# A change to a kernel

A Trainium2 kernel in raw Bass. Each change is traced through the code before it is run; then its result is given, and at the end why.

## The inputs

From the reference program:

~~~python
kernel_name = 'mk_prb_d1_jaxref_r8_a50ee6'
~~~

The reference program's inputs, by name, type and shape:

~~~text
L0_attn_x: float32 [4, 512, 128]
L0_attn_ln1_g: float32 [128]
L0_attn_ln1_b: float32 [128]
L0_attn_ln2_g: float32 [128]
L0_attn_ln2_b: float32 [128]
L0_attn_W_qkv: float32 [128, 384]
L0_attn_W_O: float32 [128, 128]
L0_attn_b_O: float32 [128]
L0_attn_W_ug: float32 [128, 256]
L0_attn_b_ug: float32 [256]
L0_attn_B_w: float32 [128, 128]
L0_attn_A: float32 [128]
L0_attn_C_w: float32 [128, 128]
L0_attn_mlp_W1: float32 [128, 512]
L0_attn_mlp_b1: float32 [512]
L0_attn_mlp_W2: float32 [512, 128]
L0_attn_mlp_b2: float32 [128]
L0_ffn_router_ln_w: float32 [128]
L0_ffn_router_ln_b: float32 [128]
L0_ffn_router_w: float32 [128, 8]
L0_ffn_router_b: float32 [8]
L0_ffn_exp_ln_w: float32 [8, 128]
L0_ffn_exp_ln_b: float32 [8, 128]
L0_ffn_w1: float32 [8, 128, 512]
L0_ffn_b1: float32 [8, 512]
L0_ffn_w2: float32 [8, 512, 128]
L0_ffn_b2: float32 [8, 128]
L0_ffn_out_ln_w: float32 [128]
L0_ffn_out_ln_b: float32 [128]
~~~

## The kernel

This version passes the check below. Parts that the changes do not touch are left out, as marked.

~~~python
from contextlib import ExitStack
import numpy as np
import concourse.bass as bass
from concourse import mybir
ALU = mybir.AluOpType
ACT = mybir.ActivationFunctionType
F32 = mybir.dt.float32
BF16 = mybir.dt.bfloat16
I32 = mybir.dt.int32
U32 = mybir.dt.uint32
AX_X = mybir.AxisListType.X
P = 128
D = 128
NB, SEQ = 4, 512
T = NB * SEQ // P
TB = SEQ // P
H, DH = 16, 8
HG = 4
W = 32
NBLK = SEQ // W
NCH = NBLK // 2
E, FF, K = 8, 512, 2
FC = FF // P
NT = (NB * SEQ * K) // P + E - 1
MB = NB * SEQ // P
EPS = 1e-5
NEG = -1e30
C_ID = 0
C_TRI = C_ID + P
C_HEAD = C_TRI + P
C_BLK = C_HEAD + H
C_MASK = C_BLK + W
C_RESET = C_MASK + 4 * W
C_IE = C_RESET + E * T
C_J = C_IE + E
C_TI = C_J + MB
C_SEL = C_TI + NT
C_ONE = C_SEL + 1
C_N = C_ONE + E
V_G1, V_B1, V_G2, V_B2, V_BU, V_A, V_RW, V_RB = range(8)
V_M1 = 8
V_N = V_M1 + FC
K_W1 = 0
K_W2 = K_W1 + FF
K_EW = K_W2 + FC * D
K_EB = K_EW + 1
K_B1 = K_EB + 1
K_B2 = K_B1 + FC
K_N = K_B2 + D
R_G, R_O, R_M2, R_OB = 0, D, 2 * D, 3 * D
R_N = 4 * D
QR = 32
RP = 3 * QR
RING = 4
STEPS = 16
LEAD = 7
MAGIC = 0x5F3759DF
def constants():
    c = np.zeros((P, C_N), np.float32)
    p = np.arange(P)
    c[:, C_ID:C_ID + P] = np.eye(P)
    c[:, C_TRI:C_TRI + P] = p[:, None] < p[None, :]
    c[:, C_HEAD:C_HEAD + H] = p[:, None] // DH == np.arange(H)[None, :]
    c[:, C_BLK:C_BLK + W] = p[:, None] // W == np.arange(W)[None, :] // DH
    q, k = p[:, None] % W, np.arange(2 * W)[None, :]
    band = (k > q) & (k <= q + W)
    c[:, C_MASK:C_MASK + 2 * W] = np.where(band & (k >= W), 0.0, NEG)
    c[:, C_MASK + 2 * W:C_MASK + 4 * W] = np.where(band, 0.0, NEG)
    c[:, C_RESET:C_RESET + E * T] = np.arange(E * T)[None, :] % T != 0
    c[:, C_IE:C_IE + E] = np.arange(E)
    c[:, C_J:C_J + MB] = np.arange(MB) * P
    c[:, C_TI:C_TI + NT] = np.arange(NT)
    c[:, C_ONE:C_ONE + E] = 1.0
    c[:, C_SEL] = p % QR == 0
    return c
def program(nc, x_d, const_d, vec_d, row_d, wqkv_d, wo_d, wug_d, bw_d, cw_d, m1_d, m2_d,
            rw_d, rb_d, pk_d, ow_d, out_d):
    xs_d = nc.dram_tensor("sorted_rows", (NT * P, D), F32).ap()
    es_d = nc.dram_tensor("expert_rows", (NT * P, D), F32).ap()
    mm = nc.tensor.matmul
    ctx = ExitStack()
    with ctx:
        def sb(name, shape, dt=F32):
            return ctx.enter_context(nc.sbuf_tensor(name, shape, dt))
        def bank(name):
            return ctx.enter_context(nc.psum_tensor(name, [P, 512], F32))
        def sem(name):
            return ctx.enter_context(nc.semaphore(name))
        const = sb("const", [P, C_N])
        vec = sb("vec", [P, V_N])
        rowp = sb("rowp", [RP, R_N], BF16)
# ... lines 92 to 97 left out
        m1 = sb("m1", [P, FF])
        m2 = sb("m2", [P, FC, D])
        rw = sb("rw", [P, E])
        rb = sb("rb", [P, E])
        ow = sb("ow", [P, D])
        wdrive = sb("wdrive", [P, D])
        identb = sb("identb", [P, P], BF16)
        maskb = sb("maskb", [P, 4 * W], BF16)
        ones = sb("ones", [P, P])
        zeros = sb("zeros", [P, D])
        half = sb("half", [P, T // 2])
        ident = const[:, C_ID:C_ID + P]
        x = sb("x", [P, T, D])
        xn = sb("xn", [P, T, D])
        xhat = sb("xhat", [P, T, D])
        xn1T = sb("xn1T", [P, T * P])
        acc = xhat
        st = sb("st", [P, T, 6])
        lnt = sb("lnt", [P, 12, T])
        topf = sb("topf", [P, K, T])
        gw = sb("gw", [P, 4, T])
        blocks = sb("blocks", [P, 4, E])
        slots = sb("slots", [P, K, T])
        sloti = sb("sloti", [P, K, T], I32)
        tcmp = sb("tcmp", [1, NT, E])
        texpf = sb("texpf", [1, 2, NT])
        texp = sb("texp", [1, NT], I32)
        xa = sb("xa", [P, SEQ])
        qT = sb("qT", [P, SEQ])
# ... lines 127 to 139 left out
        yS = sb("yS", [P, SEQ])
        mix = sb("mix", [P, 3, SEQ])
        x2 = sb("x2", [P, SEQ])
        st2 = sb("st2", [P, TB, 6])
        ln2 = sb("ln2", [P, 8, TB])
        hh = sb("hh", [P, SEQ])
        hT = sb("hT", [P, SEQ])
        gT = sb("gT", [P, FC, SEQ])
        rowf = sc[0:RP, 0, 0:R_N]
        ET = E * T
        early = gT[:, :, :].rearrange("p c n -> p (c n)")
        logit = early[:, 0:ET].rearrange("p (t e) -> p t e", e=E)
        top = early[:, ET:2 * ET].rearrange("p (t e) -> p t e", e=8)
        topi = early[:, 2 * ET:3 * ET].bitcast(U32).rearrange("p (t e) -> p t e", e=8)
        pick = early[:, 3 * ET:5 * ET].rearrange("p (k e t) -> p k e t", k=K, e=E)
        picks, tot, incl, base = (early[:, n * ET:(n + 1) * ET] for n in range(5, 9))
        slotf = early[:, 9 * ET:11 * ET].rearrange("p (k e t) -> p k e t", k=K, e=E)
        cmpj = early[:, 11 * ET:11 * ET + E * MB].rearrange("p (e j) -> p e j", e=E)
        xg = sb("xg", [P, RING, D])
        pk = sb("pk", [P, RING * K_N])
        xeT = sb("xeT", [P, 2, P])
        heT = sb("heT", [P, 2, FF])
        eo = sb("eo", [P, RING, D])
        rowsk = pk[:, 0:K * T * D].rearrange("p (k t d) -> p k t d", k=K, t=T)
        comb = sb("comb", [P, T, D])
        st3 = sb("st3", [P, T // 2, 6])
        ln3 = sb("ln3", [P, 4, T // 2])
        rstd3 = sb("rstd3", [P, T])
        GA, GB, GC = bank("GA"), bank("GB"), bank("GC")
        S = [bank("S0"), bank("S1")]
        OV, XT, EO = bank("OV"), bank("XT"), bank("EO")
        XT4 = [GA, GB, S[0], S[1]]
        x_in = [sem(f"x_in{b}") for b in range(NB)]
        w_in = sem("w_in")
        wm_in = sem("wm_in")
        wo_in = sem("wo_in")
        xs_zero = sem("xs_zero")
        zero_set = sem("zero_set")
        scattered = sem("scattered")
        row_in = [sem(f"row_in{n}") for n in range(RING)]
        pk_in = [sem(f"pk_in{n}") for n in range(RING)]
        row_out = [sem(f"row_out{n}") for n in range(RING)]
        gathered = [sem(f"gathered{b}") for b in range(NB)]
        texp_ready = sem("texp_ready")
        stored = sem("stored")
        pool_const = sem("pool_const")
        xa_ready = sem("xa_ready")
        dve = sem("dve_chain")
        comb_chain = sem("comb_chain")
        dve_setup = sem("dve_setup")
        xh_ready = sem("xh_ready")
        pe_xT = sem("pe_xT")
        act_xT = sem("act_xT")
# ... lines 193 to 203 left out
        slots_ready = sem("slots_ready")
# ... lines 205 to 213 left out
        pe_xeT, dve_xeT, pe_he, act_he, pe_eo, dve_eo = (
            sem("pe_xeT"), sem("dve_xeT"), sem("pe_he"), sem("act_he"), sem("pe_eo"), sem("dve_eo"))
        var3_ready, rstd3_ready, out_ready = sem("var3_ready"), sem("rstd3_ready"), sem("out_ready")
        block = ctx.enter_context(nc.Block())
        def tok3(ap):
            return ap.rearrange("p (t d) -> p t d", d=D)
        def chain(eng, count):
            def link(ins):
                count[0] += 1
                ins.then_inc(dve, 1)
                eng.wait_ge(dve, count[0])
            return link
        def after(t, k):
            return t[0], t[1] + k
        def tile(t):
            return t[0] * RING + t[1]
        def turn_of(t):
            return t[0] + t[1] // RING
        def exists(t):
            return not isinstance(t[0], int) or 0 <= tile(t) < NT
        def need(eng, semaphore, value):
            if not isinstance(value, int) or value > 0:
                eng.wait_ge(semaphore, value)
        def spread(b):
            heads = [(m, g) for m in range(4) for g in range(HG)]
            n = 4 if isinstance(b, int) and b == 0 else 10
            return heads[:n], heads[n:]
        def sequences(eng, attend, step, start=lambda n: None, end=lambda n: None):
            first = LEAD - 2
            attend(0, lambda n: step((0, n - STEPS + first)) if n >= STEPS - LEAD else start(n))
            with eng.Fori(1, NB - 1) as b:
                attend(b, lambda n: step(((b - 1) * (STEPS // RING), first + n)))
            drain = NT - first - (NB - 2) * STEPS
            attend(NB - 1, lambda n: step((0, NT - drain + n)) if n < drain else end(n))
        @block.sync
        def _(sp):
            for b in range(NB):
                sp.dma_start(x[:, b * TB:(b + 1) * TB, :], x_d[b].rearrange("(t p) d -> p t d", p=P)
                             ).then_inc(x_in[b], 16)
            for dst, src in ((const[:, :], const_d), (vec[:, :], vec_d), (rw[:, :], rw_d),
                             (rb[:, :], rb_d.unsqueeze(0).to_broadcast([P, E]))):
                sp.dma_start(dst, src).then_inc(w_in, 16)
            for dst, src in ((wqkv[:, :], wqkv_d), (wug[:, :], wug_d), (bw[:, :], bw_d), (rowf, row_d)):
                sp.dma_start(dst, src).then_inc(wm_in, 16)
            for dst, src in ((wo[:, :], wo_d), (cw[:, :], cw_d), (m1[:, :], m1_d),
                             (m2[:, :, :], m2_d.rearrange("(c p) d -> p c d", p=P)),
                             (ow[:, :], ow_d.unsqueeze(0).to_broadcast([P, D]))):
                sp.dma_start(dst, src).then_inc(wo_in, 16)
            sp.wait_ge(zero_set, 1)
            sp.dma_start(xs_d.rearrange("(n p) d -> p n d", p=P),
                         zeros[:, :].unsqueeze(1).to_broadcast([P, NT, D])).then_inc(xs_zero, 16)
            def load_packet(t):
                u = t[1] % RING
                need(sp, dve_eo, tile(t) - RING + 1)
                e = sp.value_load(texp[0:1, bass.ds(tile(t), 1)], min_val=0, max_val=E - 1)
                sp.dma_start(pk[:, u * K_N:(u + 1) * K_N], pk_d[bass.ds(e, 1)].rearrange("a p n -> p (a n)")
                             ).then_inc(pk_in[u], 16)
            def load_rows(t):
                u = t[1] % RING
                need(sp, pe_xeT, tile(t) - RING + 1)
                sp.dma_start(xg[:, u, :], xs_d[bass.ds(tile(t) * P, P), :]).then_inc(row_in[u], 16)
            def store(t):
                sp.wait_ge(dve_eo, tile(t) + 1)
                sp.dma_start(es_d[bass.ds(tile(t) * P, P), :], eo[:, t[1] % RING, :]
                             ).then_inc(row_out[t[1] % RING], 16)
            sp.wait_ge(texp_ready, 1)
            for n in range(RING):
                load_packet((0, n))
            sp.wait_ge(scattered, 16 * K * T)
            for n in range(RING):
                load_rows((0, n))
            quads = (NT - RING) // RING
            with sp.Fori(0, quads) as j:
                for u in range(RING):
                    load_rows((j, u + RING))
                    load_packet((j, u + RING))
                    store((j, u))
            for n in range(quads * RING, NT):
                if n + RING < NT:
                    load_rows((0, n + RING))
                    load_packet((0, n + RING))
                store((0, n))
            for b in range(NB):
                sp.wait_ge(out_ready, b + 1)
                sp.dma_start(out_d[b].rearrange("(t p) d -> p t d", p=P), comb[:, b * TB:(b + 1) * TB, :]
                             ).then_inc(stored, 16)
            sp.wait_ge(stored, 16 * NB)
        @block.gpsimd
        def _(pool):
            pool.memset(zeros[:, :], 0.0).then_inc(zero_set, 1)
            pool.memset(half[:, :], -0.5).then_inc(pool_const, 1)
            pool.memset(ones[:, :], 1.0).then_inc(pool_const, 1)
            pool.memset(kx[:, :, :, 0:W], 0.0).then_inc(pool_const, 1)
            pool.wait_ge(pool_const, 3)
            pool.wait_ge(slots_ready, 1)
            pool.wait_ge(xs_zero, 16)
            pool.wait_ge(xh_ready, NB)
            for k in range(K):
                for t in range(T):
                    pool.indirect_dma_start(xs_d, bass.IndirectOffsetOnAxis(ap=sloti[:, k, t:t + 1], axis=0),
                                            xhat[:, t, :], None).then_inc(scattered, 16)
            def norm2(b):
                pool.wait_ge(var_ready, b + 1)
                pool.tensor_tensor(ln2[:, 4, :], ln2[:, 3, :], half[:, 0:TB], ALU.pow).then_inc(rstd_ready, 1)
            with pool.Fori(0, NB - 1) as b:
                norm2(b)
            for u in range(RING):
                pool.wait_ge(row_out[u], 16 * ((NT - 1 - u) // RING + 1))
            for b in range(NB):
                if b == NB - 1:
                    norm2(NB - 1)
                for t in range(TB * b, TB * b + TB):
                    for k in range(K):
                        pool.indirect_dma_start(rowsk[:, k, t, :], None, es_d,
                                                bass.IndirectOffsetOnAxis(ap=sloti[:, k, t:t + 1], axis=0)
                                                ).then_inc(gathered[b], 16)
            for h in range(2):
                pool.wait_ge(var3_ready, h + 1)
                pool.tensor_tensor(rstd3[:, h * T // 2:(h + 1) * T // 2], ln3[:, 3, :], half[:, :], ALU.pow
                                   ).then_inc(rstd3_ready, 1)
        @block.scalar
        def _(act):
            def norm(tiles):
                for t in tiles:
                    ins = act.activation(xn[:, t, :], x[:, t, :], ACT.Identity, scale=lnt[:, 5, t:t + 1],
                                         bias=lnt[:, 10, t:t + 1])
                ins.then_inc(norm1, 1)
            act.wait_ge(nmr_ready, 1)
            norm(range(T // 4))
            act.wait_ge(w_in, 64)
            for b in range(NB):
                act.wait_ge(pe_xT, b + 1)
                if b >= 2:
# ... lines 347 to 349 left out
                act.activation(xa[:, :] if b == 0 else xn1T[:, b * SEQ:(b + 1) * SEQ], XT4[b][:, :], ACT.Identity,
                               scale=vec[:, V_G1:V_G1 + 1], bias=vec[:, V_B1:V_B1 + 1]
                               ).then_inc(xa_ready if b == 0 else act_xn, 1)
            norm(range(T // 4, T))
            def start(n):
                if n == 1:
                    act.wait_ge(diff_ready, 1)
                    act.activation(gw[:, 2, :], gw[:, 3, :], ACT.Exp).then_inc(diff_exp, 1)
            act.sem_inc(act_gelu, FC)
            act.sem_inc(act_y, 1)
            act.wait_ge(pool_const, 3)
            def attend(b, beside):
                act.wait_ge(pe_q, b + 1)
                act.activation(qT[:, :], GA[:, :], ACT.Identity, scale=float(DH) ** -0.5).then_inc(act_q, 1)
                act.wait_ge(pe_k, b + 1)
                act.wait_ge(dve_kx, b + 1)
                need(act, act_kx, b)
                act.activation(kT[:, :], GB[:, :], ACT.Identity).then_inc(act_k, 1)
                beside(0)
                act.wait_ge(pe_drive, b + 1)
                act.wait_ge(dve_scan, b + 1)
                act.activation(drive[:, :], GC[:, :], ACT.Identity, bias=vec[:, V_BU:V_BU + 1]).then_inc(act_drive, 1)
                act.wait_ge(act_k, b + 1)
                act.wait_ge(pe_scores, NCH * b + NCH)
                mine = spread(b)[1]
                for i, (m, g) in enumerate(mine):
                    ins = act.activation(kx[:, m, g, W:], kT[:, :], ACT.Identity,
                                         scale=const[:, C_HEAD + 4 * g + m:C_HEAD + 4 * g + m + 1])
                    if i == len(mine) - 3:
                        beside(1)
                ins.then_inc(act_kx, 1)
                act.wait_ge(pe_gate, b + 2)
                act.activation(gate[:, :], GB[:, :], ACT.Tanh, scale=0.5).then_inc(act_gate, 1)
                beside(2)
                beside(3)
                for c in range(NCH):
                    act.wait_ge(dve_sub, NCH * b + c + 3)
                    act.wait_ge(dve_pT, NCH * b + c + 1)
                    act.activation(pr[:, c % 2, :], sc[:, c % 2, :], ACT.Exp).then_inc(act_exp, 1)
                act.wait_ge(pe_y, b + 1)
                act.activation(yS[:, :], GA[:, :], ACT.Identity).then_inc(act_y, 1)
                for n in range(4, 9):
                    beside(n)
                act.wait_ge(pe_hT, b + 1)
                act.activation(hT[:, :], GB[:, :], ACT.Identity, scale=vec[:, V_G2:V_G2 + 1],
                               bias=vec[:, V_B2:V_B2 + 1]).then_inc(act_hT, 1)
                beside(9)
                act.wait_ge(pe_mlp2, b + 1)
                for c in range(FC):
                    act.wait_ge(pe_mlp1, FC * b + c + 1)
                    act.activation(gT[:, c, :], [GA, GB, GC, GA][c][:, :], ACT.Gelu,
                                   bias=vec[:, V_M1 + c:V_M1 + c + 1]).then_inc(act_gelu, 1)
                for n in range(10, STEPS):
                    beside(n)
            def gelu(t):
                u, i = t[1] % 2, tile(t)
                act.wait_ge(pe_he, i + 1)
                need(act, pe_eo, i - 1)
                b1 = (t[1] % RING) * K_N + K_B1
                for c in range(FC):
                    ins = act.activation(heT[:, u, c * P:(c + 1) * P], S[u][:, c * P:(c + 1) * P], ACT.Gelu,
                                         bias=pk[:, b1 + c:b1 + c + 1])
                ins.then_inc(act_he, 1)
            def step(t):
                if exists(after(t, 1)):
                    gelu(after(t, 1))
            def weigh(h):
                for b in range(2 * h, 2 * h + 2):
                    act.wait_ge(gathered[b], 16 * K * TB)
                for t in range(h * T // 2, (h + 1) * T // 2):
                    ins = act.activation(comb[:, t, :], rowsk[:, 0, t, :], ACT.Identity, scale=gw[:, 0, t:t + 1])
                ins.then_inc(act_weigh, 1)
            def end(n):
                if n == 6:
                    act.wait_ge(gates, 3)
                    weigh(0)
            sequences(act, attend, step, start=start, end=end)
            weigh(1)
        @block.tensor
        def _(pe):
            pe.wait_ge(w_in, 64)
            def turn(b):
                pe.wait_ge(xh_ready, b + 1)
                for t in range(TB):
                    last = nc.tensor.transpose(XT4[b][:, t * P:(t + 1) * P],
                                               xhat[:, b * TB + t, :], ident)
                last.then_inc(pe_xT, 1)
            def route(b):
                pe.wait_ge(act_xT, b + 1)
                for t in range(TB):
                    n = b * TB + t
                    last = mm(GC[:, n * E:(n + 1) * E], xrT[:, b % 2, t * P:(t + 1) * P], rw[:, :],
                              start=True, stop=True)
                last.then_inc(pe_logit, 1)
            turn(0)
            for b in range(NB):
# ... lines 446 to 448 left out
            def start(n):
                if n == 0:
                    pe.wait_ge(picks_ready, 1)
                    pe.wait_ge(pool_const, 3)
                    mm(XT[:, 0:ET], const[:, C_TRI:C_TRI + P], picks, start=True, stop=True)
                    mm(EO[:, 0:ET], ones[:, :], picks, start=True, stop=True).then_inc(pe_rank, 1)
            pe.sem_inc(pe_scores, NCH)
            pe.sem_inc(pe_gate, 1)
# ... lines 457 to 461 left out
            def bias_row(out, at):
                mm(out, sel0[:, :], rowp[:, at:at + D].unsqueeze(1).to_broadcast([RP, TB, D]),
                   start=True, stop=False, skip_group_check=True)
            def sums(out, h):
                q, k = slice(h * SEQ // 2, (h + 1) * SEQ // 2), slice(h * NBLK // 2, (h + 1) * NBLK // 2)
                for s in range(2):
                    for g in range(HG):
                        last = mm(out[g * W:(g + 1) * W, q], const[:, C_BLK:C_BLK + W], pT[:, k, g, s, :],
                                  start=(s == 0), stop=(s == 1), skip_group_check=True)
                last.then_inc(pe_den, 1)
            def per_tile(out, lhs, rhs, h=None):
                for t in range(TB) if h is None else range(h * TB // 2, (h + 1) * TB // 2):
                    last = mm(out[:, t * P:(t + 1) * P], lhs[:, t * P:(t + 1) * P], rhs, start=False,
                              stop=(t == TB - 1), skip_group_check=True)
                return last
            def pv(kb, first):
                n = 2 if kb + 1 < NBLK else 1
                lo = pT[:, kb, 0, 1, :]
                for g in range(HG):
                    rhs = bass.AP(lo.tensor, lo.offset + g * 2 * W, [list(lo.ap[0]), [HG * 2 * W - W, n], [1, W]])
                    last = mm(OV[g * W:(g + 1) * W, kb * W:(kb + n) * W], vx[:, kb, g * W:(g + 1) * W], rhs,
                              start=first, stop=(kb == NBLK - 1), skip_group_check=True)
                return last
            def attend(b, beside):
                pe.wait_ge(xa_ready, b + 1)
                pe.wait_ge(act_gelu, FC * b + 4)
                mm(GA[:, :], wqkv[:, 0:D], xa[:, :], start=True, stop=True).then_inc(pe_q, 1)
                mm(GB[:, :], wqkv[:, D:2 * D], xa[:, :], start=True, stop=True).then_inc(pe_k, 1)
                beside(0)
                mm(GC[:, :], wdrive[:, :], xa[:, :], start=True, stop=True).then_inc(pe_drive, 1)
                pe.wait_ge(act_q, b + 1)
                wv = wqkv[:, 2 * D:3 * D].rearrange("p (g m d) -> p g m d", g=HG, m=4)
                for kb in range(NBLK):
                    for m in range(4):
                        last = mm(GA[m * W:(m + 1) * W, kb * W:(kb + 1) * W], xa[:, kb * W:(kb + 1) * W],
                                  wv[:, :, m, :], start=True, stop=True)
                last.then_inc(pe_v, 1)
                pe.wait_ge(act_k, b + 1)
                bias_row(GB[:, :], R_G)
                per_tile(GB, xa, wug[:, D:2 * D]).then_inc(pe_gate, 1)
                for n in range(1, 4):
                    beside(n)
                pe.wait_ge(dve_kx, b + 2)
                pe.wait_ge(act_kx, b + 1)
                if isinstance(b, int) and b == 0:
                    pe.wait_ge(act_xn, NB - 1)
                    pe.wait_ge(wo_in, 16 * 5)
                else:
                    pe.wait_ge(act_he, NT if isinstance(b, int) else (b - 1) * STEPS + LEAD - 2 + 5)
                for c in range(NCH + 3):
                    if c < NCH:
                        pe.wait_ge(dve_sub, NCH * b + c + 1)
                        m0 = maskb[:, 0:4 * W].rearrange("p (a k) -> p a k", a=2).unsqueeze(2).to_broadcast([P, 2, HG, 2 * W]) \
                            if c == 0 else maskb[:, 2 * W:4 * W].unsqueeze(1).to_broadcast([P, 2 * HG, 2 * W])
                        mm(S[c % 2][:, :], identb[:, :], m0, start=True, stop=False, skip_group_check=True)
                        for k in range(2):
                            j = 2 * c + k
                            for m in range(4):
                                last = mm(S[c % 2][m * W:(m + 1) * W, k * 256:(k + 1) * 256],
                                          qT[:, j * W:(j + 1) * W], kx[:, m, :, j * W:(j + 2) * W],
                                          start=False, stop=(k == 1), skip_group_check=True)
                        last.then_inc(pe_scores, 1)
                    if c == 3:
                        pe.wait_ge(dve_scan, b + 2)
                        pe.wait_ge(dve_vx, b + 1)
                        for t in range(TB):
                            last = mm(GA[:, t * P:(t + 1) * P], states[:, t * P:(t + 1) * P], cw[:, :],
                                      start=True, stop=True)
                        last.then_inc(pe_y, 1)
                        pe.wait_ge(dve_acc, b + 1)
                    if c >= 3:
# ... lines 533 to 540 left out
                last = pv(NBLK - 1, False)
                last.then_inc(pe_pv, 1)
                pe.wait_ge(act_gate, b + 1)
                sums(GB, 1)
# ... lines 545 to 549 left out
                for h in range(2):
                    pe.wait_ge(dve_oT, 2 * b + h + 1)
                    last = per_tile(GC, oT, wo[:, :], h)
                last.then_inc(pe_attn, 1)
                for n in range(6, 9):
                    beside(n)
                pe.wait_ge(dve_h, b + 1)
                for t in range(TB):
                    last = nc.tensor.transpose(GB[:, t * P:(t + 1) * P], hh[:, t * P:(t + 1) * P], ident)
                last.then_inc(pe_hT, 1)
                beside(9)
                pe.wait_ge(act_hT, b + 1)
                for c in range(FC):
# ... lines 563 to 566 left out
                    if c == 3:
                        pe.wait_ge(act_gelu, FC * b + 5)
                    mm([GA, GB, GC, GA][c][:, :], m1[:, c * P:(c + 1) * P], hT[:, :], start=True, stop=True
                       ).then_inc(pe_mlp1, 1)
                beside(10)
                bias_row(OV[:, :], R_M2)
                for c in range(FC):
                    pe.wait_ge(act_gelu, FC * b + c + 5)
                    for t in range(TB):
                        last = mm(OV[:, t * P:(t + 1) * P], gT[:, c, t * P:(t + 1) * P], m2[:, c, :],
                                  start=False, stop=(c == FC - 1), skip_group_check=True)
                last.then_inc(pe_mlp2, 1)
                for n in range(11, STEPS):
                    beside(n)
            def rows_T(t):
                i, u = tile(t), t[1] % RING
                pe.wait_ge(row_in[u], 16 * turn_of(t) + 16)
                need(pe, dve_xeT, i)
                nc.tensor.transpose(XT[:, 0:P], xg[:, u, :], ident).then_inc(pe_xeT, 1)
            def layer1(t):
                i, u, w = tile(t), t[1] % 2, (t[1] % RING) * K_N + K_W1
                pe.wait_ge(dve_xeT, i + 1)
                pe.wait_ge(pk_in[t[1] % RING], 16 * turn_of(t) + 16)
                need(pe, act_he, i - 1)
                for c in range(FC):
                    last = mm(S[u][:, c * P:(c + 1) * P], pk[:, w + c * P:w + (c + 1) * P], xeT[:, u, :],
                              start=True, stop=True)
                last.then_inc(pe_he, 1)
            def layer2(t):
                i, u, w = tile(t), t[1] % 2, (t[1] % RING) * K_N + K_W2
                pe.wait_ge(act_he, i + 1)
                need(pe, dve_eo, i)
                for c in range(FC):
                    last = mm(EO[:, 0:P], heT[:, u, c * P:(c + 1) * P], pk[:, w + c * P:w + (c + 1) * P],
                              start=(c == 0), stop=(c == FC - 1))
                last.then_inc(pe_eo, 1)
            def step(t):
                for part, k in ((rows_T, 2), (layer1, 1), (layer2, 0)):
                    if exists(after(t, k)):
                        part(after(t, k))
            sequences(pe, attend, step, start=start)
        @block.vector
        def _(v):
# ... lines 610 to 612 left out
            def moments(stats, out, done=dve):
                me, ve, mo, vo = (stats[:, :, n] for n in (1, 2, 4, 5))
                tt(out[:, 0, :], me, mo, ALU.add).then_inc(done, 1)
                tt(out[:, 1, :], me, mo, ALU.subtract).then_inc(done, 1)
                tt(out[:, 2, :], ve, vo, ALU.add).then_inc(done, 1)
                return 3
# ... lines 619 to 629 left out
            v.wait_ge(dve, count[0])
            ts(lnt[:, 0, :], lnt[:, 0, :], 0.5, None, ALU.mult).then_inc(dve, 1)
            count[0] += 1
            link(tt(lnt[:, 1, :], lnt[:, 1, :], lnt[:, 1, :], ALU.mult))
# ... lines 634 to 649 left out
            for b in range(NB):
                for t in range(TB * b, TB * b + TB):
                    ins = ts(xhat[:, t, :], x[:, t, :], lnt[:, 0, t:t + 1], lnt[:, 7, t:t + 1], ALU.subtract, ALU.mult)
                ins.then_inc(xh_ready, 1)
            v.wait_ge(w_in, 64)
            v.wait_ge(wm_in, 64)
            tt(wdrive[:, :], bw[:, :], wug[:, 0:D], ALU.add).then_inc(dve_setup, 1)
            v.tensor_copy(identb[:, :], ident).then_inc(dve_setup, 1)
            v.tensor_copy(maskb[:, :], const[:, C_MASK:C_MASK + 4 * W]).then_inc(dve_setup, 1)
            link(tt(rowf[:, R_M2:R_M2 + D], rowf[:, R_M2:R_M2 + D], rowf[:, R_OB:R_OB + D], ALU.add))
            link(v.tensor_copy(rowp[:, :], rowf))
# ... lines 661 to 664 left out
            v.tensor_copy(rowp[2 * QR:RP, :], rowf[2 * QR:RP]).then_inc(dve_setup, 1)
            v.wait_ge(pool_const, 3)
            ts(sel0[:, :], ones[0:RP, :], const[0:RP, C_SEL:C_SEL + 1], None, ALU.mult).then_inc(dve_setup, 1)
            v.wait_ge(pe_logit, NB)
            link(tt(logit[:, :, :], GC[:, 0:T * E].rearrange("p (t e) -> p t e", e=E),
                    rb[:, :].unsqueeze(1).to_broadcast([P, T, E]), ALU.add))
# ... lines 671 to 704 left out
            link(ins)
            v.tensor_copy(sloti[:, :, :], slots[:, :, :]).then_inc(slots_ready, 1)
            link(tt(tcmp[:, :, :], const[0:1, C_TI:C_TI + NT].unsqueeze(2).to_broadcast([1, NT, E]),
                    blocks[0:1, 1, :].unsqueeze(1).to_broadcast([1, NT, E]), ALU.is_ge))
# ... lines 709 to 711 left out
            def start(n):
                if n == 4:
                    v.wait_ge(diff_exp, 1)
                    ts(gw[:, 3, :], gw[:, 2, :], 1.0, None, ALU.add).then_inc(gates, 1)
                    v.wait_ge(gates, 1)
                    v.reciprocal(gw[:, 0, :], gw[:, 3, :]).then_inc(gates, 1)
                    v.wait_ge(gates, 2)
                    tt(gw[:, 1, :], gw[:, 2, :], gw[:, 0, :], ALU.mult).then_inc(gates, 1)
            CH = 11
            k0 = count[0]
            def attend(b, beside):
                n = [0]
                def link1(ins):
                    n[0] += 1
                    ins.then_inc(dve, 1)
                    v.wait_ge(dve, b * CH + k0 + n[0])
# ... lines 728 to 763 left out
                for h in range(2):
# ... lines 765 to 768 left out
                    v.wait_ge(pe_pv, b + 2)
                    tt(oT[:, q], OV[:, q], rden[:, q], ALU.mult).then_inc(dve_oT, 1)
                    if h == 0:
                        beside(4)
# ... lines 773 to 776 left out
                v.wait_ge(pe_attn, b + 1)
                tt(mix[:, 1, :], GC[:, :], yS[:, :], ALU.subtract).then_inc(dve_attn, 1)
                v.wait_ge(dve_attn, b + 1)
                v.wait_ge(act_gate, b + 1)
# ... lines 781 to 787 left out
                v.wait_ge(dve, b * CH + k0 + n[0])
                link1(ts(ln2[:, 0, :], ln2[:, 0, :], 0.5, None, ALU.mult))
                link1(tt(ln2[:, 1, :], ln2[:, 1, :], ln2[:, 1, :], ALU.mult))
                link1(stt(ln2[:, 2, :], ln2[:, 1, :], D / 4, ln2[:, 2, :], ALU.mult, ALU.add))
                ts(ln2[:, 3, :], ln2[:, 2, :], 1.0 / D, EPS, ALU.mult, ALU.add).then_inc(var_ready, 1)
                if not (isinstance(b, int) and b == NB - 1):
                    v.wait_ge(pe_gate, b + 2)
                    v.tensor_copy(xa[:, :], xn1T[:, bass.ds((b + 1) * SEQ, SEQ)]).then_inc(xa_ready, 1)
                beside(7)
                v.wait_ge(rstd_ready, b + 1)
                for t in range(TB):
                    ins = ts(hh[:, t * D:(t + 1) * D], x2[:, t * D:(t + 1) * D], ln2[:, 0, t:t + 1],
                             ln2[:, 4, t:t + 1], ALU.subtract, ALU.mult)
                ins.then_inc(dve_h, 1)
                beside(8)
                link1(tt(mix[:, 0, :], x2[:, :], x[:, bass.ds(b * TB, TB), :].rearrange("p t d -> p (t d)"), ALU.add))
                for k in range(9, 11):
                    beside(k)
                v.wait_ge(pe_mlp2, b + 2)
                v.wait_ge(scattered, 16 * K * T)
                tt(acc[:, bass.ds(b * TB, TB), :].rearrange("p t d -> p (t d)"), OV[:, :], mix[:, 0, :], ALU.add
                   ).then_inc(dve_acc, 1)
                for k in range(11, STEPS):
                    beside(k)
                assert n[0] == CH, n[0]
            def rows_T(t):
                i, u, w = tile(t), t[1] % 2, (t[1] % RING) * K_N
                v.wait_ge(pe_xeT, i + 1)
                v.wait_ge(pk_in[t[1] % RING], 16 * turn_of(t) + 16)
                need(v, pe_he, i - 1)
                ts(xeT[:, u, :], XT[:, 0:P], pk[:, w + K_EW:w + K_EW + 1], pk[:, w + K_EB:w + K_EB + 1],
                   ALU.mult, ALU.add).then_inc(dve_xeT, 1)
            def finish(t):
                i, u, w = tile(t), t[1] % RING, (t[1] % RING) * K_N + K_B2
                v.wait_ge(pe_eo, i + 1)
                need(v, row_out[u], 16 * turn_of(t))
                tt(eo[:, u, :], EO[:, 0:P], pk[:, w:w + D], ALU.add).then_inc(dve_eo, 1)
            def step(t):
                for part, k in ((rows_T, 2), (finish, 0)):
                    if exists(after(t, k)):
                        part(after(t, k))
# ... lines 829 to 833 left out
                def link3(ins):
                    n[0] += 1
                    ins.then_inc(comb_chain, 1)
                    v.wait_ge(comb_chain, n[0])
# ... lines 838 to 857 left out
            def out(h):
                v.wait_ge(rstd3_ready, h + 1)
                for b in range(2 * h, 2 * h + 2):
                    for t in range(b * TB, b * TB + TB):
                        ins = stt(comb[:, t, :], comb[:, t, :], rstd3[:, t:t + 1], acc[:, t, :], ALU.mult, ALU.add)
                    ins.then_inc(out_ready, 1)
            def end(n):
                if n == 9:
                    combine(0)
# ... lines 867 to 870 left out
def kernel(**inputs):
# ... lines 872 to 874 left out
    def at(n):
        return a["L0_attn_" + n]
    def ft(n):
        return a["L0_ffn_" + n]
# ... lines 879 to 885 left out
    pk = np.concatenate(
        [ft("w1"), ft("w2").reshape(E, FC, P, D).transpose(0, 2, 1, 3).reshape(E, P, FC * D),
         ft("exp_ln_w")[:, :, None], ft("exp_ln_b")[:, :, None], ft("b1").reshape(E, FC, P).transpose(0, 2, 1),
         np.broadcast_to(ft("b2")[:, None, :], (E, P, D))], axis=2)
# ... lines 890 to 896 left out
    args = [nc.dram_tensor(f"in_{n}", v.shape, mybir.dt.from_np(v.dtype), kind="ExternalInput").ap()
            for n, v in arrays.items()]
    out = nc.dram_tensor("out_0", (NB, SEQ, D), F32, kind="ExternalOutput").ap()
# ... lines 900 to 903 left out
~~~

## The check

Each version is built for the chip and then run in the instruction-level simulator with its race detector on. The run must end, and the outputs must be finite and agree with the reference within bounds. A version can fail by a data race, a semaphore race, a deadlock, NaN or inf, wrong values, a read of memory that it has not written, or a refusal by the build. The simulator fills memory that was never written with NaN and refuses most reads of bytes that still belong to an earlier tile.

## Change 1, to the kernel above

~~~diff
--- before.py
+++ after.py
@@ -36,7 +36,9 @@
 C_TI = C_J + MB
 C_SEL = C_TI + NT
 C_ONE = C_SEL + 1
-C_N = C_ONE + E
+C_ID0 = C_ONE + E
+C_PAD = C_ID0 + K * T
+C_N = C_PAD + 1
 V_G1, V_B1, V_G2, V_B2, V_BU, V_A, V_RW, V_RB = range(8)
 V_M1 = 8
 V_N = V_M1 + FC
@@ -52,8 +54,9 @@
 QR = 32
 RP = 3 * QR
 RING = 4
-STEPS = 16
-LEAD = 7
+STEPS = 12
+LEAD = 9
+DR = D + 1
 MAGIC = 0x5F3759DF
 def constants():
     c = np.zeros((P, C_N), np.float32)
@@ -72,11 +75,14 @@
     c[:, C_TI:C_TI + NT] = np.arange(NT)
     c[:, C_ONE:C_ONE + E] = 1.0
     c[:, C_SEL] = p % QR == 0
+    for n in range(K * T):
+        c[:, C_ID0 + n] = n * P + p
+    c[:, C_PAD] = K * T * P + p
     return c
 def program(nc, x_d, const_d, vec_d, row_d, wqkv_d, wo_d, wug_d, bw_d, cw_d, m1_d, m2_d,
             rw_d, rb_d, pk_d, ow_d, out_d):
-    xs_d = nc.dram_tensor("sorted_rows", (NT * P, D), F32).ap()
-    es_d = nc.dram_tensor("expert_rows", (NT * P, D), F32).ap()
+    xs_d = nc.dram_tensor("sorted_rows", (NT * P, DR), F32).ap()
+    es_d = nc.dram_tensor("expert_rows", ((K * T + 1) * P, D), F32).ap()
     mm = nc.tensor.matmul
     ctx = ExitStack()
     with ctx:
@@ -104,12 +110,13 @@
         identb = sb("identb", [P, P], BF16)
         maskb = sb("maskb", [P, 4 * W], BF16)
         ones = sb("ones", [P, P])
-        zeros = sb("zeros", [P, D])
+        padding = sb("padding", [P, DR])
         half = sb("half", [P, T // 2])
         ident = const[:, C_ID:C_ID + P]
         x = sb("x", [P, T, D])
         xn = sb("xn", [P, T, D])
-        xhat = sb("xhat", [P, T, D])
+        xrow = sb("xrow", [P, T, DR])
+        xhat = xrow[:, :, 0:D]
         xn1T = sb("xn1T", [P, T * P])
         acc = xhat
         st = sb("st", [P, T, 6])
@@ -155,7 +162,8 @@
         picks, tot, incl, base = (early[:, n * ET:(n + 1) * ET] for n in range(5, 9))
         slotf = early[:, 9 * ET:11 * ET].rearrange("p (k e t) -> p k e t", k=K, e=E)
         cmpj = early[:, 11 * ET:11 * ET + E * MB].rearrange("p (e j) -> p e j", e=E)
-        xg = sb("xg", [P, RING, D])
+        xg = sb("xg", [P, RING, DR])
+        ids = sb("ids", [P, RING], I32)
         pk = sb("pk", [P, RING * K_N])
         xeT = sb("xeT", [P, 2, P])
         heT = sb("heT", [P, 2, FF])
@@ -175,11 +183,12 @@
         wo_in = sem("wo_in")
         xs_zero = sem("xs_zero")
         zero_set = sem("zero_set")
+        pool_ids = sem("pool_ids")
         scattered = sem("scattered")
         row_in = [sem(f"row_in{n}") for n in range(RING)]
         pk_in = [sem(f"pk_in{n}") for n in range(RING)]
         row_out = [sem(f"row_out{n}") for n in range(RING)]
-        gathered = [sem(f"gathered{b}") for b in range(NB)]
+        gathered = [sem(f"gathered{h}") for h in range(2)]
         texp_ready = sem("texp_ready")
         stored = sem("stored")
         pool_const = sem("pool_const")
@@ -238,13 +247,27 @@
             heads = [(m, g) for m in range(4) for g in range(HG)]
             n = 4 if isinstance(b, int) and b == 0 else 10
             return heads[:n], heads[n:]
-        def sequences(eng, attend, step, start=lambda n: None, end=lambda n: None):
+        def sequences(eng, attend, step, start=lambda n: None, end=lambda n: None, unroll=False):
             first = LEAD - 2
-            attend(0, lambda n: step((0, n - STEPS + first)) if n >= STEPS - LEAD else start(n))
-            with eng.Fori(1, NB - 1) as b:
-                attend(b, lambda n: step(((b - 1) * (STEPS // RING), first + n)))
             drain = NT - first - (NB - 2) * STEPS
-            attend(NB - 1, lambda n: step((0, NT - drain + n)) if n < drain else end(n))
+            def lead(n):
+                start(n)
+                late = n - 8
+                if late >= 0:
+                    for s in range(late, late + 1 if n < STEPS - 1 else LEAD):
+                        step((0, s - 2))
+            attend(0, lead)
+            if unroll:
+                for b in range(1, NB - 1):
+                    attend(b, lambda n: step((0, (b - 1) * STEPS + first + n)))
+            else:
+                with eng.Fori(1, NB - 1) as b:
+                    attend(b, lambda n: step(((b - 1) * (STEPS // RING), first + n)))
+            def last(n):
+                if n < drain:
+                    step((0, NT - drain + n))
+                end(n)
+            attend(NB - 1, last)
         @block.sync
         def _(sp):
             for b in range(NB):
@@ -259,9 +282,9 @@
                              (m2[:, :, :], m2_d.rearrange("(c p) d -> p c d", p=P)),
                              (ow[:, :], ow_d.unsqueeze(0).to_broadcast([P, D]))):
                 sp.dma_start(dst, src).then_inc(wo_in, 16)
-            sp.wait_ge(zero_set, 1)
+            sp.wait_ge(zero_set, 2)
             sp.dma_start(xs_d.rearrange("(n p) d -> p n d", p=P),
-                         zeros[:, :].unsqueeze(1).to_broadcast([P, NT, D])).then_inc(xs_zero, 16)
+                         padding[:, :].unsqueeze(1).to_broadcast([P, NT, DR])).then_inc(xs_zero, 16)
             def load_packet(t):
                 u = t[1] % RING
                 need(sp, dve_eo, tile(t) - RING + 1)
@@ -271,11 +294,8 @@
             def load_rows(t):
                 u = t[1] % RING
                 need(sp, pe_xeT, tile(t) - RING + 1)
+                need(sp, pool_ids, tile(t) - RING + 1)
                 sp.dma_start(xg[:, u, :], xs_d[bass.ds(tile(t) * P, P), :]).then_inc(row_in[u], 16)
-            def store(t):
-                sp.wait_ge(dve_eo, tile(t) + 1)
-                sp.dma_start(es_d[bass.ds(tile(t) * P, P), :], eo[:, t[1] % RING, :]
-                             ).then_inc(row_out[t[1] % RING], 16)
             sp.wait_ge(texp_ready, 1)
             for n in range(RING):
                 load_packet((0, n))
@@ -287,12 +307,16 @@
                 for u in range(RING):
                     load_rows((j, u + RING))
                     load_packet((j, u + RING))
-                    store((j, u))
-            for n in range(quads * RING, NT):
-                if n + RING < NT:
-                    load_rows((0, n + RING))
-                    load_packet((0, n + RING))
-                store((0, n))
+            for n in range((quads + 1) * RING, NT):
+                load_rows((0, n))
+                load_packet((0, n))
+            for u in range(RING):
+                sp.wait_ge(row_out[u], 16 * ((NT - 1 - u) // RING + 1))
+            for h in range(2):
+                for k in range(K):
+                    sp.dma_start(rowsk[:, k, h * T // 2:(h + 1) * T // 2, :],
+                                 es_d[bass.ds((k * T + h * T // 2) * P, T // 2 * P), :].rearrange(
+                                     "(t p) d -> p t d", p=P)).then_inc(gathered[h], 16)
             for b in range(NB):
                 sp.wait_ge(out_ready, b + 1)
                 sp.dma_start(out_d[b].rearrange("(t p) d -> p t d", p=P), comb[:, b * TB:(b + 1) * TB, :]
@@ -300,33 +324,49 @@
             sp.wait_ge(stored, 16 * NB)
         @block.gpsimd
         def _(pool):
-            pool.memset(zeros[:, :], 0.0).then_inc(zero_set, 1)
+            pool.memset(padding[:, 0:D], 0.0).then_inc(zero_set, 1)
             pool.memset(half[:, :], -0.5).then_inc(pool_const, 1)
             pool.memset(ones[:, :], 1.0).then_inc(pool_const, 1)
             pool.memset(kx[:, :, :, 0:W], 0.0).then_inc(pool_const, 1)
             pool.wait_ge(pool_const, 3)
-            pool.wait_ge(slots_ready, 1)
-            pool.wait_ge(xs_zero, 16)
-            pool.wait_ge(xh_ready, NB)
+            pool.wait_ge(w_in, 64)
+            pool.tensor_copy(padding[:, D:DR].bitcast(I32), const[:, C_PAD:C_PAD + 1]).then_inc(zero_set, 1)
             for k in range(K):
+                if k:
+                    pool.wait_ge(scattered, 16 * T * k)
+                pool.tensor_copy(xrow[:, :, D:DR].rearrange("p t d -> p (t d)").bitcast(I32),
+                                 const[:, C_ID0 + k * T:C_ID0 + (k + 1) * T]).then_inc(pool_const, 1)
+                pool.wait_ge(pool_const, 4 + k)
+                if k == 0:
+                    pool.wait_ge(slots_ready, 1)
+                    pool.wait_ge(xs_zero, 16)
+                    pool.wait_ge(xh_ready, NB)
                 for t in range(T):
                     pool.indirect_dma_start(xs_d, bass.IndirectOffsetOnAxis(ap=sloti[:, k, t:t + 1], axis=0),
-                                            xhat[:, t, :], None).then_inc(scattered, 16)
-            def norm2(b):
+                                            xrow[:, t, :], None).then_inc(scattered, 16)
+            def attend(b, beside):
+                for n in range(7):
+                    beside(n)
                 pool.wait_ge(var_ready, b + 1)
                 pool.tensor_tensor(ln2[:, 4, :], ln2[:, 3, :], half[:, 0:TB], ALU.pow).then_inc(rstd_ready, 1)
-            with pool.Fori(0, NB - 1) as b:
-                norm2(b)
-            for u in range(RING):
-                pool.wait_ge(row_out[u], 16 * ((NT - 1 - u) // RING + 1))
-            for b in range(NB):
-                if b == NB - 1:
-                    norm2(NB - 1)
-                for t in range(TB * b, TB * b + TB):
-                    for k in range(K):
-                        pool.indirect_dma_start(rowsk[:, k, t, :], None, es_d,
-                                                bass.IndirectOffsetOnAxis(ap=sloti[:, k, t:t + 1], axis=0)
-                                                ).then_inc(gathered[b], 16)
+                for n in range(7, STEPS):
+                    beside(n)
+            def take_ids(t):
+                u = t[1] % RING
+                pool.wait_ge(row_in[u], 16 * turn_of(t) + 16)
+                need(pool, row_out[u], 16 * turn_of(t))
+                pool.tensor_copy(ids[:, u:u + 1], xg[:, u, D:DR].bitcast(I32)).then_inc(pool_ids, 1)
+            def scatter(t):
+                u = t[1] % RING
+                pool.wait_ge(dve_eo, tile(t) + 1)
+                pool.wait_ge(pool_ids, tile(t) + 1)
+                pool.indirect_dma_start(es_d, bass.IndirectOffsetOnAxis(ap=ids[:, u:u + 1], axis=0),
+                                        eo[:, u, :], None).then_inc(row_out[u], 16)
+            def step(t):
+                for part, k in ((take_ids, 2), (scatter, 0)):
+                    if exists(after(t, k)):
+                        part(after(t, k))
+            sequences(pool, attend, step, unroll=True)
             for h in range(2):
                 pool.wait_ge(var3_ready, h + 1)
                 pool.tensor_tensor(rstd3[:, h * T // 2:(h + 1) * T // 2], ln3[:, 3, :], half[:, :], ALU.pow
@@ -414,13 +454,12 @@
                 if exists(after(t, 1)):
                     gelu(after(t, 1))
             def weigh(h):
-                for b in range(2 * h, 2 * h + 2):
-                    act.wait_ge(gathered[b], 16 * K * TB)
+                act.wait_ge(gathered[h], 16 * K)
                 for t in range(h * T // 2, (h + 1) * T // 2):
                     ins = act.activation(comb[:, t, :], rowsk[:, 0, t, :], ACT.Identity, scale=gw[:, 0, t:t + 1])
                 ins.then_inc(act_weigh, 1)
             def end(n):
-                if n == 6:
+                if n == 9:
                     act.wait_ge(gates, 3)
                     weigh(0)
             sequences(act, attend, step, start=start, end=end)
@@ -507,7 +546,8 @@
                     pe.wait_ge(act_xn, NB - 1)
                     pe.wait_ge(wo_in, 16 * 5)
                 else:
-                    pe.wait_ge(act_he, NT if isinstance(b, int) else (b - 1) * STEPS + LEAD - 2 + 5)
+                    pe.wait_ge(act_he, min(NT, (b - 1) * STEPS + LEAD - 2 + 5) if isinstance(b, int) else
+                               (b - 1) * STEPS + LEAD - 2 + 5)
                 for c in range(NCH + 3):
                     if c < NCH:
                         pe.wait_ge(dve_sub, NCH * b + c + 1)
@@ -582,7 +622,7 @@
                 i, u = tile(t), t[1] % RING
                 pe.wait_ge(row_in[u], 16 * turn_of(t) + 16)
                 need(pe, dve_xeT, i)
-                nc.tensor.transpose(XT[:, 0:P], xg[:, u, :], ident).then_inc(pe_xeT, 1)
+                nc.tensor.transpose(XT[:, 0:P], xg[:, u, 0:D], ident).then_inc(pe_xeT, 1)
             def layer1(t):
                 i, u, w = tile(t), t[1] % 2, (t[1] % RING) * K_N + K_W1
                 pe.wait_ge(dve_xeT, i + 1)
@@ -805,7 +845,7 @@
                     beside(k)
                 v.wait_ge(pe_mlp2, b + 2)
                 v.wait_ge(scattered, 16 * K * T)
-                tt(acc[:, bass.ds(b * TB, TB), :].rearrange("p t d -> p (t d)"), OV[:, :], mix[:, 0, :], ALU.add
+                tt(acc[:, bass.ds(b * TB, TB), :], tok3(OV[:, :]), tok3(mix[:, 0, :]), ALU.add
                    ).then_inc(dve_acc, 1)
                 for k in range(11, STEPS):
                     beside(k)
~~~

### Trace

1. The diff in order.
   - `const` gains `C_ID0` (32 columns) and `C_PAD`, 33 floats in all. `STEPS` becomes 12, `LEAD` 9, `DR` 129.
   - `xs_d` rows become 129 wide, and `es_d` becomes 33·128 rows.
   - `zeros` becomes `padding`; `xhat` becomes a view of `xrow`; `xg` widens; `ids` and `pool_ids` are new; `gathered` has two entries.
   - `sequences` is rewritten, with `unroll`.
   - Sync waits `zero_set` 2, adds a `pool_ids` wait, drops `store`, and loads `rowsk` with plain DMAs.
   - Pool writes ids, scatters 129-wide rows, and runs the steps with `take_ids` and `scatter`.
   - ACT waits `gathered[h]` and weighs at n 9.
   - PE's `act_he` bound changes, and its transpose reads `0:D`.
   - DVE's `acc` write becomes 3-D.

2. Step numbering. NT = 32+7 = 39, first = 7, drain = 39-7-24 = 8. `lead` gives n=8 step -2, n=9 step -1, n=10 step 0, and n=11 `s` 3..8, so steps 1..6. Block b=1 gives 7..18, b=2 gives 19..30, and the last block 31..38 at n 0..7. Nothing is skipped or repeated. In the Fori, `t[0]` = 3(b-1) adds 12(b-1) tiles, a multiple of 4, so ring slot and parity from `t[1]` stay right. The highest loop tile is 30+2 = 32, below 39.

3. Does PE wait for an `act_he` that cannot arrive? At b=1, n 0..3 are steps 7..10, so layer1 and gelu reach tile 11 and `act_he` is 12. The wait is 0+7+5 = 12. At b=2 it is 24. At b=3 steps reach 34 and gelu tile 35, count 36; `min(39, 36)` = 36. Each wait is met and also covers every gelu still reading the S banks.

4. Sync's ring. Quads = 35//4 = 8, so the loop loads tiles 4..35 and the tail 36..38. `load_rows` of tile 4 needs `pe_xeT` 1 and `pool_ids` 1, from steps -2; packet 4 needs `dve_eo` 1, from step 0. Tile 4 is first wanted at step 2. The tail's packet 38 needs `dve_eo` 35, from step 34, while tile 38 is wanted at step 36. No cycle appears here.

5. Could Pool's ordering block the others? Pool does n 0..6, waits `var_ready`, writes `ln2[:, 4]`, then does n 7... DVE raises `var_ready` before `beside(7)` and waits `rstd_ready` after it. DVE's `beside(7)` at step t needs `row_out` for tile t-4, scattered at Pool's step t-4, already issued. Its rows for t+2 need `pool_ids` t-1, from step t-4. Pool therefore reaches `pow` without DVE's later work.

6. Block 0 on PE: `beside(8)` transposes tile 0 before the `dve_h` wait. That needs `row_in[0]`, hence `scattered` 512, hence `slots_ready`, `xs_zero` and `xh_ready` 4, all raised by work before DVE's `attend`. Layer1(0) at n=9 needs DVE `rows_T(0)` at `beside(8)`, after `dve_h` is raised. Gelu(0) is ACT's `beside(9)`, and layer2(0) is at PE's n=10. Each producer stands earlier in its stream. The PE lines inside the score loop are partly left out.

7. Id columns. Pool waits `w_in` 64, the full count of four DMAs, then copies `C_PAD` (4096+p) as int32 into `padding[:, 128]`; `memset` covers 0..127. Both raise `zero_set`, and sync waits for 2, so all 129 columns are written before the fill DMA. For k=0, `xrow[:, t, 128]` gets t·128+p and `pool_const` 4 is awaited. For k=1 the overwrite waits `scattered` 256, the total of all sixteen k=0 DMAs. Values up to 4223 are exact. Other engines' waits for `pool_const` 3 stay sound, because Pool itself waits for 3 before adding the fourth.

8. Is the operand `xrow[:, :, D:DR].rearrange("p t d -> p (t d)")` legal? Its dims are step 129 count 16 and step 1 count 1; the unit dim drops out and leaves [128,16] at step 129 elements. The `acc` operand, where d is 128 and a merge would be false, was moved to 3-D. `acc` writes only columns 0..127, after `scattered` 512.

9. `ids` and `eo`. `take_ids(4)` waits `row_in[0]` 32 and `row_out[0]` 16, so scatter 0 has finished reading `ids[:, 0]`. Scatter t waits `pool_ids` t+1 and `dve_eo` t+1. `finish(4)` waits `row_out[0]` 16 before rewriting `eo`. Sync reloads `xg` only after both PE and Pool have read it. DMAs of one slot are serialised, so their semaphore counts cannot mix.

10. Rows in `es_d`. A real row carries (k·16+t)·128+p, each id once, and 32·128 ids cover rows 0..4095. Sync waits `row_out` 160, 160, 160, 144, which sum to 39 DMAs, before loading. `rowsk` overlays `pk` (4096 of 4632 columns); `finish` is the last reader of each packet and precedes its scatter. Each `gathered[h]` gets two DMAs and ACT waits 32. Both halves therefore see written, correctly placed rows. `combine` is partly left out, so its own wait cannot be seen.

11. Do scatters overlap? Filler rows carry 4096+p. In one DMA partition p holds an xs row congruent to p, so indices are unique within it. Across DMAs they repeat: there are 7·128 fillers, and wholly unused tiles lie together at the end. If tiles 37 and 38 are filler, scatter 38 waits `dve_eo` 39 and `pool_ids` 39 but not `row_out[1]` of tile 37. The Trainium skill's DMA page says DMAs through one queue are not ordered in their writes. So two writes to rows 4096..4223 can be in flight together. These rows are never read, so values are unharmed. Whether the detector compares the run-time rows of indirect writes is not settled by the code: the old scatters to `xs_d` were also unordered, though on distinct rows.

12. The end. ACT's `weigh(0)` at n=9 of block 3 needs scatter 38, which is Pool's n=7 after `dve_eo` 39 from DVE's n=7. All precede it. Space growth is about 132+64+16+16 bytes plus 4 for padding. The total cannot be formed with lines left out.

13. Weighing. Counts, ring reuse, ids and gathers close. The riskiest new access is the repeated write to the filler rows of `es_d`, harmless to results and possibly reported as a race. The lines that keep real data sound are sync's `row_out` waits before the `rowsk` loads. The forecast is a pass, with a data race as the main alternative.

Verdict before the run: it passes the check (chance of passing: 66 in 100).

### Result

The version failed with a data race.

~~~text
RaceCondition: Single-core race (core 0)
WRITE(expert_rows) without proper synchronization with prior op WRITE(expert_rows) that updates row_out3 to 144, but this WRITE only waited on row_out3 >= 128. Both are SDMA packets (numbered per (queue, engine) ring, over the whole run, in the order their producers registered them): prior is packet #67 on SWDGE queue 0 (qPoolDynamic) engine 8; current is packet #68 on SWDGE queue 0 (qPoolDynamic) engine 8: same ring (engine 8), but no packet from #67 up to (not including) #68 carries DMB or WB, and a bit on the later packet itself orders nothing before it. Remedy: DMB or WB on the earlier pac [cut]
Prior Instruction I-747 :  PL DMACopy out=[dt.float32@expert_rows_set:[[128, 4224], [1, 128]]] in=[dt.float32@eo_set+384:[[512, 128], [1, 128]], dt.int32@ids_set+3:[[4, 128], [1, 1]], R[Pool_last_index_745]] queue=qPoolDynamic mode=Copy oob_is_err=True cce_op=AluOpType.bypass single_packet=False ant_dge_precooked=False  update:S[row_out3]+=16
Current Instruction I-755 :  PL DMACopy out=[dt.float32@expert_rows_set:[[128, 4224], [1, 128]]] in=[dt.float32@eo_set:[[512, 128], [1, 128]], dt.int32@ids_set:[[4, 128], [1, 1]], R[Pool_last_index_753]] queue=qPoolDynamic mode=Copy oob_is_err=True cce_op=AluOpType.bypass single_packet=False ant_dge_precooked=False  update:S[row_out0]+=16
~~~

## Trying a fix

Step 11 found it: I-747 is tile 35's scatter (`row_out3` 144, `ids_set+3`), I-755 tile 36's (slot 0), both writing filler rows of `expert_rows`; only tile 31's 128 was awaited. The message is cut. Each `scatter` needs its predecessor's full count, which covers all pairs and keeps `C_PAD`.

~~~diff
--- before.py
+++ after.py
@@ -361,4 +361,7 @@
                 pool.wait_ge(dve_eo, tile(t) + 1)
                 pool.wait_ge(pool_ids, tile(t) + 1)
+                prev = after(t, -1)
+                if exists(prev):
+                    pool.wait_ge(row_out[prev[1] % RING], 16 * turn_of(prev) + 16)
                 pool.indirect_dma_start(es_d, bass.IndirectOffsetOnAxis(ap=ids[:, u:u + 1], axis=0),
                                         eo[:, u, :], None).then_inc(row_out[u], 16)
~~~

Tile 36 now waits for `row_out[3]` at 144, and by induction every scatter follows the full completion of all earlier ones. Pool is unrolled, so the indices are integers; tile 0 has no predecessor. The awaited DMA is already issued, so no cycle arises, and the next increment of that semaphore is issued after the wait. No space is added. What remains is a fault in the final loads or weighing that the race hid. Chance of passing: 87 in 100.

The patched version passed the check.

The run confirms that the wait on the previous tile's `row_out` removes the race, and the check finds no further fault in the patched version; it was not run on a chip. The fault is cured, but with more order than needed: tiles whose rows are all distinct no longer overlap their scatters either. A filler block in `es_d` for each ring slot would do too (not run), if the fill of `xs_d` gave the rows of each tile the ids of its slot's block, since scatters of one slot are already ordered.

## Why change 1 failed

Two DMAs that can be in flight together and write the same bytes need a full completion count between them; sharing a ring orders no write after a write. The rule is in the message and in the Trainium skill's DMA page. Before the change, each store had rows of its own, `es_d[bass.ds(tile(t) * P, P), :]`. On a chip the writes would be unordered too, but no load reads the filler rows, so no output is harmed (not run).

The trace in hindsight. Step 11 reached the cause but left the case open because the old scatters to `xs_d` were unordered "though on distinct rows". That distinctness is what made the old ones clean and is absent here, so the comparison argued for a race. Step 13 let two unordered writes to the same bytes weigh towards a pass because nothing reads them, although the check fails any data race, read or not.

Step 11 also took only the last pair as its example. In the steady state `take_ids` for t+2 orders scatter t after tile t-2, so each adjacent pair is open. The last `take_ids`, for tile 38, waits for scatter 34, so no wait orders scatters 35 to 38 among themselves, and the window is widest where wholly unused tiles lie together. The patched version closes every such pair.

To carry over. When padding entries of an indirect scatter share dummy destination rows, check that scatters in flight together cannot name the same row. Under a race check, unordered writes to one row fail even if nothing reads it.
